# A change to a kernel

A Trainium2 kernel in raw Bass. Each change is traced through the code before it is run; then its result is given, and at the end why.

## The inputs

From the reference program:

~~~python
kernel_name = 'mk_gps_d1_gnn_r32_79edb9'
~~~

The reference program's inputs, by name, type and shape:

~~~text
x: float32 [3125, 256]
src: int32 [53125]
dst: int32 [53125]
L0_gnn_W: float32 [256, 256]
L0_gnn_b: float32 [256]
L0_gnn_gamma: float32 [256]
L0_gnn_beta: float32 [256]
L0_mix_w_qkv: float32 [256, 768]
L0_mix_b_qkv: float32 [768]
L0_mix_norm_g: float32 [256]
L0_mix_norm_b: float32 [256]
L0_mix_w_fc1: float32 [256, 768]
L0_mix_b_fc1: float32 [768]
L0_mix_w_fc2: float32 [768, 256]
L0_mix_b_fc2: float32 [256]
L0_ffn_Wr: float32 [256, 8]
L0_ffn_br: float32 [8]
L0_ffn_ln_g: float32 [8, 256]
L0_ffn_ln_b: float32 [8, 256]
L0_ffn_W1: float32 [8, 256, 1024]
L0_ffn_b1: float32 [8, 1024]
L0_ffn_W2: float32 [8, 1024, 256]
L0_ffn_b2: float32 [8, 256]
~~~

## The kernel

This version passes the check below. Parts that the changes do not touch are left out, as marked.

~~~python
from contextlib import ExitStack, contextmanager
import concourse.bass as bass
from concourse import mybir
F32 = mybir.dt.float32
BF16 = mybir.dt.bfloat16
F16 = mybir.dt.float16
I32 = mybir.dt.int32
U32 = mybir.dt.uint32
ALU = mybir.AluOpType
ACT = mybir.ActivationFunctionType
AX_X = mybir.AxisListType.X
RMAX = bass.bass_isa.ReduceOp.max
P = 128
EPS = 1e-5
CHUNK = 5
GT = 8
UP = 256.0
PARTS = ((0, 0), (0, 1), (1, 0))
SLOTS = 4
def held(eng, passed, sem, value):
    eng.wait_ge(sem, value)
    if not isinstance(value, int):
        eng.sem_inc(passed, 1)
class Chain:
    def __init__(self, eng, sem, passed):
        self.eng, self.sem, self.passed = eng, sem, passed
        self.base = 0
        self.n = 0
    def __call__(self, ins):
        ins.then_inc(self.sem, 1)
        self.n += 1
        held(self.eng, self.passed, self.sem, self.base + self.n)
    @contextmanager
    def loop(self, trips, per):
        start = self.n
        with self.eng.Fori(0, trips) as i:
            self.base, self.n = i * per + start, 0
            yield i
            assert self.n == per, (self.n, per)
        self.base, self.n = 0, start + trips * per
def gps_layer(nc, x, src, dst, gW, gb, ggamma, gbeta, wqkv, bqkv, ng, nb, wfc1, bfc1, wfc2, bfc2,
              Wr, br, lng, lnb, W1, b1, W2, b2, out):
    N, D = x.shape
    NE = src.shape[0]
    E, _, H = W1.shape
    HID = wfc1.shape[1]
    K = D // P
    KM = HID // P
    KH = H // P
    T = -(-N // P)
    LAST = N - (T - 1) * P
    NC = T // CHUNK
    G = -(-NE // (P * GT))
    EG = P * GT
    EL = NE - (G - 1) * EG
    EROW, EREM = EL // GT, EL % GT
    HI = 32
    PAD_DST = P * HI + P - 1
    TOPK = 2
    HD = 64
    SCALE = float(HD) ** -0.5
    W = TOPK * N // P + E
    WC = K * H + KH * D
    EARLY = 1
    assert T == NC * CHUNK and D == K * P and 2 * T + 2 == G and G % SLOTS == 0 and G // 2 == T + 1
    table = nc.dram_tensor("h_table", (T * P, D), F32).ap()
    slots = nc.dram_tensor("slot_rows", ((W + 1) * P, D), F32).ap()
    yrows = nc.dram_tensor("expert_rows", (W * P, D), F32).ap()
    with ExitStack() as ctx:
        ctx.enter_context(nc.allow_non_contiguous_dma("index lists of eight edges a partition"))
        def sb(name, shape, dt=F32):
            return ctx.enter_context(nc.sbuf_tensor(name, shape, dt))
        def sem(name):
            return ctx.enter_context(nc.semaphore(name))
        wall = sb("wall", [P, E * WC])
        acc = sb("acc", [P, T + 1, D])
        xn = sb("xn", [P, T, D])
        cursor = [EARLY * WC]
        def room(cols):
            a = cursor[0]
            cursor[0] += cols
            assert cursor[0] <= E * WC
            return wall[:, a:a + cols]
# ... lines 84 to 112 left out
        NV = 2 * K + KM + K + 2 * E * K + E * KH
# ... lines 114 to 121 left out
        ident = sb("ident", [P, P])
# ... lines 123 to 127 left out
        before = sb("before", [P, P])
        ones = sb("ones", [P, P])
        zeros = room(512)
        gb_b = sb("gb_b", [P, D])
        gg_b = sb("gg_b", [P, D])
        gbe_b = sb("gbe_b", [P, D])
        wr_s = sb("wr_s", [P, K, E])
        br_s = sb("br_s", [1, E])
# ... lines 136 to 146 left out
        wide_f = sb("wide_f", [P, 1])
# ... lines 148 to 151 left out
        dinv = sb("dinv", [P, T])
        st = sb("st", [P, T, 6])
        small = sb("small", [P, 4, T])
        mean = sb("mean", [P, T])
        var = sb("var", [P, T])
        std = sb("std", [P, T])
        rstd = sb("rstd", [P, T])
        x2s = sb("x2s", [P, CHUNK, D])
        xre = sb("xre", [P, CHUNK, D])
        x2T = sb("x2T", [P, K, P])
        lg = sb("lg", [P, T, E])
        pr = sb("pr", [P, T, E])
        m1 = sb("m1", [P, T, E])
# ... lines 165 to 183 left out
        def late(cols):
            a = c2[0]
            c2[0] += cols
            assert c2[0] <= (T + 1) * D
            return acc_flat[:, a:a + cols]
# ... lines 189 to 199 left out
        bank = [ctx.enter_context(nc.psum_tensor(f"bank{i}", [P, 512], F32)) for i in range(8)]
        w1e = wall[:, :].rearrange("p (e c) -> p e c", e=E)
        wpair = wall[:, :].bitcast(F16).rearrange("p (n h) -> p n h", h=2)
        NFC = (K * HID + KM * D) // 1024
        CC = 1024
        split_hi = [xre[:, 2 * b:2 * b + 2, :].rearrange("p u d -> p (u d)").bitcast(F16) for b in range(2)]
        passed = sem("passed")
        cleared = sem("cleared")
        iotas = sem("iotas")
# ... lines 209 to 217 left out
        dve_step = sem("dve_step")
# ... lines 219 to 224 left out
        var_ready = sem("var_ready")
        std_ready = sem("std_ready")
# ... lines 227 to 257 left out
        aggregated = sem("aggregated")
# ... lines 259 to 266 left out
        fc1_lo = sem("fc1_lo")
        fc2_ps = sem("fc2_ps")
        mix_added = sem("mix_added")
        xre_in = sem("xre_in")
        xre_used = sem("xre_used")
        x2_ready = sem("x2_ready")
        x2T_ps = sem("x2T_ps")
        x2T_ready = sem("x2T_ready")
        lg_ps = sem("lg_ps")
        lg_ready = sem("lg_ready")
        rt_dve = sem("routing_dve")
        rt_act = sem("routing_act")
        rt_pe = sem("routing_pe")
        pos_ready = sem("pos_ready")
# ... lines 281 to 299 left out
        picked = [sem(f"picked{c}") for c in range(NC)]
        out_ready = sem("out_ready")
        out_stored = sem("out_stored")
        NW = 5
        block = ctx.enter_context(nc.Block())
        @block.sync
        def _(sp):
            sp.wait_ge(cleared, 4)
            sp.dma_start(xn[:, 0:T - 1, :], x[0:(T - 1) * P, :].rearrange("(t p) d -> p t d", p=P)).then_inc(x_in, 16)
            sp.dma_start(xn[0:LAST, T - 1, :], x[(T - 1) * P:N, :]).then_inc(x_in, 16)
            for buf, vec in ((dst_i, dst), (src_i[:, :], src)):
                v = buf[:, 0:G * GT].rearrange("p (g j) -> p g j", j=GT)
                sp.dma_start(v[:, 0:G - 1, :], vec[0:(G - 1) * EG].rearrange("(g p j) -> p g j", p=P, j=GT)).then_inc(edges_in, 16)
                sp.dma_start(v[0:EROW, G - 1, :], vec[(G - 1) * EG:(G - 1) * EG + EROW * GT].rearrange("(p j) -> p j", j=GT)).then_inc(edges_in, 16)
                sp.dma_start(v[EROW:EROW + 1, G - 1, 0:EREM], vec[NE - EREM:NE].rearrange("(p j) -> p j", p=1)).then_inc(edges_in, 16)
            sp.dma_start(gW_s, gW.rearrange("(k p) n -> p k n", p=P)).then_inc(weights_in, 16)
            sp.dma_start(wqkv_s, wqkv.rearrange("(k p) n -> p k n", p=P)).then_inc(weights_in, 16)
            sp.dma_start(wfc1_s, wfc1.rearrange("(k p) n -> p k n", p=P)).then_inc(weights_in, 16)
            sp.dma_start(wfc2_s, wfc2.rearrange("(k p) n -> p k n", p=P)).then_inc(weights_in, 16)
            sp.dma_start(wr_s[:, :, :], Wr.rearrange("(k p) n -> p k n", p=P)).then_inc(weights_in, 16)
            def load_expert(e, done):
                sp.dma_start(w1e[:, e, 0:K * H].rearrange("p (k n) -> p k n", k=K),
                             W1[e].rearrange("(k p) n -> p k n", p=P)).then_inc(done, 16)
                sp.dma_start(w1e[:, e, K * H:WC].rearrange("p (k n) -> p k n", k=KH),
                             W2[e].rearrange("(k p) n -> p k n", p=P)).then_inc(done, 16)
            for e in range(EARLY):
                load_expert(e, early_in)
            sp.wait_ge(consts, 1)
            sp.dma_start(slots.rearrange("(w p) d -> p w d", p=P),
                         zeros[:, 0:D].unsqueeze(1).to_broadcast([P, W + 1, D])).then_inc(slots_zeroed, 16)
            for c in range(NC):
                sp.wait_ge(table_ready, c + 1)
                sp.dma_start(table[c * CHUNK * P:(c + 1) * CHUNK * P, :].rearrange("(t p) d -> p t d", p=P),
                             acc[:, c * CHUNK:(c + 1) * CHUNK, :]).then_inc(table_stored, 16)
            sp.wait_ge(aggregated, 1)
            sp.wait_ge(mix_added, T + 1)
            sp.wait_ge(idx_ready, G + 1)
            sp.wait_ge(slots_zeroed, 16)
            for e in range(EARLY, E):
                load_expert(e, late_in)
            for c in range(NC):
                if c:
                    sp.wait_ge(xre_used, c)
                a = c * CHUNK
                n = CHUNK if c < NC - 1 else CHUNK - 1
                sp.dma_start(xre[:, 0:n, :], x[a * P:(a + n) * P, :].rearrange("(t p) d -> p t d", p=P)).then_inc(xre_in, 16)
                if c == NC - 1:
                    sp.dma_start(xre[0:LAST, CHUNK - 1, :], x[(T - 1) * P:N, :]).then_inc(xre_in, 16)
            sp.wait_ge(rows_routed, 16 * TOPK * T)
            sp.sem_inc(xe_transposed, 1)
            with sp.Fori(0, W) as w:
                held(sp, passed, xe_transposed, w + 1)
                sp.dma_start(xe, slots[bass.ts(w, P), :]).then_inc(xe_in, 16)
                e = sp.value_load(tile_e[0:1, bass.ds(w, 1)], min_val=0, max_val=E - 1)
                held(sp, passed, y_ready, w + 1)
                sp.dma_start(b2t[:, w % 2, :], b2[e, :].partition_broadcast(P)).then_inc(bias_in, 16)
            sp.wait_ge(xe_transposed, W + 1)
            sp.dma_start(xe, slots[W * P:(W + 1) * P, :]).then_inc(xe_in, 16)
            for c in range(NC):
                a = c * CHUNK
                n = CHUNK if c < NC - 1 else CHUNK - 1
                sp.wait_ge(out_ready, c + 1)
                sp.dma_start(out[a * P:(a + n) * P, :].rearrange("(t p) d -> p t d", p=P), xn[:, a:a + n, :]).then_inc(out_stored, 16)
            sp.dma_start(out[(T - 1) * P:N, :], xn[0:LAST, T - 1, :]).then_inc(out_stored, 16)
            sp.wait_ge(out_stored, 16 * (NC + 1))
        @block.gpsimd
        def _(pool):
            g = nc.gpsimd
            g.memset(xn[:, T - 1, :], 0.0).then_inc(cleared, 1)
            g.memset(dst_i[:, (G - 1) * GT:], PAD_DST).then_inc(cleared, 1)
            g.memset(src_i[:, (G - 1) * GT:], 0).then_inc(cleared, 1)
            g.memset(xre[:, CHUNK - 1, :], 0.0).then_inc(cleared, 1)
            g.iota(iota_i, pattern=[[1, P]], base=0, channel_multiplier=0).then_inc(iotas, 1)
            g.iota(iotap_i[:, :], pattern=[[0, 1]], base=0, channel_multiplier=1).then_inc(iotas, 1)
            g.memset(acc[:, T, :], 0.0).then_inc(cleared, 1)
            pool.wait_ge(extremes, 1)
            g.partition_all_reduce(gall[:, :, :].rearrange("p a g -> p (a g)"), gm[:, :, :].rearrange("p a g -> p (a g)"), P, RMAX).then_inc(extremes_all, 1)
            pool.sem_inc(halves_summed, 2 * SLOTS)
            pool.wait_ge(edges_in, 96)
            g.tensor_copy(idx_s[0][:, :], src_i[:, 0:GT]).then_inc(idx_ready, 1)
            pool.wait_ge(table_stored, 16 * NC)
            def gather(g_, slot, turn_before):
                held(pool, passed, halves_summed, 2 * g_ + 2)
                held(pool, passed, idx_ready, g_ + 1)
                for j in range(GT):
                    g.indirect_dma_start(ring[:, slot * GT + j, :], None, table,
                                         bass.IndirectOffsetOnAxis(ap=idx_s[slot][:, j:j + 1].bitcast(U32), axis=0)).then_inc(gathered[slot], 16)
                    if j == GT // 2 - 1:
                        if turn_before is not None:
                            held(pool, passed, gathered[slot - 1], turn_before * (16 * GT))
                            pool.sem_inc(groups_ready, 1)
                        g.tensor_copy(idx_s[(slot + 1) % SLOTS][:, :], src_i[:, bass.ds((g_ + 1) * GT, GT)]).then_inc(idx_ready, 1)
            gather(0, 0, None)
            TURNS = (G - 1) // SLOTS
# ... lines 394 to 396 left out
            for g_ in range(SLOTS * TURNS + 1, G):
                gather(g_, g_ % SLOTS, TURNS + 1)
            pool.wait_ge(gathered[(G - 1) % SLOTS], G // SLOTS * (16 * GT))
            pool.sem_inc(groups_ready, 1)
            pool.wait_ge(windows_known, 1)
            wide = pool.value_load(wide_i[0:1, 0:1], min_val=0, max_val=1)
            with pool.If(wide):
                pool.wait_ge(groups_added, G + 1)
                g.dma_start(acc[:, 0:T, :], table.rearrange("(t p) d -> p t d", p=P)).then_inc(wide_reloaded, 16)
                pool.wait_ge(idx_ready, G + 1)
                pool.sem_inc(wide_summed, 1)
                with pool.Fori(0, G) as q:
                    held(pool, passed, wide_summed, q * T + 1)
                    g.tensor_copy(idx_s[0][:, :], src_i[:, bass.ds(q * GT, GT)]).then_inc(wide_idx, 1)
                    held(pool, passed, wide_idx, q + 1)
                    for j in range(GT):
                        g.indirect_dma_start(ring[:, j, :], None, table,
                                             bass.IndirectOffsetOnAxis(ap=idx_s[0][:, j:j + 1].bitcast(U32), axis=0)).then_inc(wide_gathered, 16)
            pool.wait_ge(pos_ready, 1)
            pool.wait_ge(slots_zeroed, 16)
            for t in range(T):
                n = P if t < T - 1 else LAST
                for j in range(TOPK):
                    g.indirect_dma_start(slots, bass.IndirectOffsetOnAxis(ap=pos_i[0:n, j, t:t + 1].bitcast(U32), axis=0),
                                         acc[0:n, t, :], None).then_inc(rows_routed, 16)
            with pool.Fori(0, W) as w:
                held(pool, passed, y_ready, w + (TOPK + 1))
                g.dma_start(yrows[bass.ts(w, P), :], ys).then_inc(y_stored, 16)
            pool.wait_ge(y_stored, 16 * W)
            for t in range(T):
                n = P if t < T - 1 else LAST
                for j, y in enumerate((y1, y2)):
                    g.indirect_dma_start(y[0:n, t, :], None, yrows,
                                         bass.IndirectOffsetOnAxis(ap=pos_i[0:n, j, t:t + 1].bitcast(U32), axis=0)).then_inc(picked[t // CHUNK], 16)
        @block.scalar
        def _(act):
# ... lines 433 to 437 left out
            act.dma_start(vrow[VB1:VB1 + E * KH, :], b1.rearrange("e (k p) -> (e k) p", p=P)).then_inc(vrows_in, 16)
            act.dma_start(bqkv_s[0:1, :], bqkv.unsqueeze(0)).then_inc(rows_in, 16)
            act.dma_start(bfc2_s[0:1, :], bfc2.unsqueeze(0)).then_inc(rows_in, 16)
            act.dma_start(br_s[:, :], br.unsqueeze(0)).then_inc(rows_in, 16)
            for buf, vec in ((gb_b, gb), (gg_b, ggamma), (gbe_b, gbeta)):
                act.dma_start(buf[:, :], vec.partition_broadcast(P)).then_inc(bcast_in, 16)
            act.wait_ge(vcol_ps, 1)
            s.activation(vcol[:, :], bank[7][:, 0:NV], ACT.Copy).then_inc(vcol_ok, 1)
            act.wait_ge(wT_ps, 1)
            s.activation(gWT, bank[6][:, :].rearrange("p (k n) -> p k n", k=K), ACT.Copy).then_inc(wT_ok, 1)
            act.wait_ge(wT_ps, 2)
            s.activation(wqT, bank[7][:, :].rearrange("p (k n) -> p k n", k=K), ACT.Copy).then_inc(wT_ok, 1)
            for c in range(NC):
                act.wait_ge(var_ready, c + 1)
                s.activation(std[:, c * CHUNK:(c + 1) * CHUNK], var[:, c * CHUNK:(c + 1) * CHUNK], ACT.Sqrt).then_inc(std_ready, 1)
            act.wait_ge(ln1_done, NC)
            act.wait_ge(cleared, 5)
            act.wait_ge(weights_in, 80)
            for c in range(NFC):
                a = slice(c * CC, (c + 1) * CC)
                if c:
                    act.wait_ge(fc_split, c)
                s.activation(wfc_hi[0], wfc[:, a], ACT.Copy, scale=UP).then_inc(fc_hi, 1)
                act.wait_ge(fc_lo, c + 1)
                s.activation(wfc_pair[:, a, 0], wfc_hi[0], ACT.Copy).then_inc(fc_split, 1)
            act.sem_inc(xs_used, 1)
            with act.Fori(0, T) as t:
                held(act, passed, xs_used, t + 1)
                s.activation(xs, xn[:, t, :], ACT.Copy).then_inc(xs_ready, 1)
                held(act, passed, xT_ps, t + 1)
                s.activation(xT_s, bank[2][:, 0:D].rearrange("p (k n) -> p k n", k=K), ACT.Copy).then_inc(xT_ready, 1)
                held(act, passed, h_ps, t + 1)
                s.activation(acc[:, t, :], bank[4][:, 0:D], ACT.Copy).then_inc(h_ready, 1)
            act.wait_ge(var_ready, NC + 1)
            s.activation(std[:, :], var[:, :], ACT.Sqrt).then_inc(std_ready, 1)
            act.wait_ge(sm_pe, 1)
# ... lines 474 to 486 left out
            with act.Fori(0, T) as t:
                s.activation(xs, xn[:, t, :], ACT.Copy).then_inc(xs_ready, 1)
                held(act, passed, xT_ps, t + (T + 1))
                s.activation(xT_s, bank[2][:, 0:D].rearrange("p (k n) -> p k n", k=K), ACT.Copy).then_inc(xT_ready, 1)
            act.wait_ge(var_ready, NC + 2)
            s.activation(std[:, :], var[:, :], ACT.Sqrt).then_inc(std_ready, 1)
            def mixer_activate(t):
                held(act, passed, fc1_ps, t + 1)
                held(act, passed, fc1_lo, t + 1)
                for m in range(KM):
                    ins = s.activation(h1_f[:, m * P:(m + 1) * P], bank[2 + m // 4][:, m % 4 * P:(m % 4 + 1) * P], ACT.Gelu,
                                       bias=vcol[:, VF1 + m:VF1 + m + 1], scale=1.0 / UP)
                ins.then_inc(fc1_act, 1)
                held(act, passed, fc1_act, t + 1)
            mixer_activate(0)
            s.activation(h1[0], h1_f, ACT.Copy).then_inc(fc1_hi, 1)
            with act.Fori(0, T - 1) as i:
                mixer_activate(i + 1)
                held(act, passed, fc2_ps, i + 1)
                s.activation(h1[0], h1_f, ACT.Copy).then_inc(fc1_hi, 1)
            for c in range(NC):
                for b in range(3):
                    act.wait_ge(var_ready, NC + 3 + 3 * c + b)
                    s.activation(std[:, 0:CHUNK], var[:, 0:CHUNK], ACT.Sqrt).then_inc(std_ready, 1)
                for u in range(CHUNK):
                    t = c * CHUNK + u
                    act.wait_ge(x2T_ps, t + 1)
                    s.activation(x2T[:, :, :], bank[2][:, 0:D].rearrange("p (k n) -> p k n", k=K), ACT.Copy).then_inc(x2T_ready, 1)
                    act.wait_ge(lg_ps, t + 1)
                    s.activation(lg[:, t, :], bank[4][:, 0:E], ACT.Copy).then_inc(lg_ready, 1)
            act.wait_ge(rt_dve, 1)
            s.activation(pr[:, :, :], lg[:, :, :], ACT.Exp).then_inc(rt_act, 1)
            act.wait_ge(early_in, 32 * EARLY)
            act.wait_ge(late_in, 32 * (E - EARLY))
            act.sem_inc(split_low, 1)
            with act.Fori(0, E * WC // CC // 2) as i:
                for b in range(2):
                    c = 2 * i + b
                    s.activation(split_hi[b], wall[:, bass.ts(c, CC)], ACT.Copy, scale=UP).then_inc(split_cast, 1)
                for b in range(2):
                    c = 2 * i + b
                    held(act, passed, split_low, c + 2)
                    s.activation(wpair[:, bass.ts(c, CC), 0], split_hi[b], ACT.Copy).then_inc(weights_split, 1)
                held(act, passed, weights_split, 2 * i + 2)
            b1_cols = vcol[:, VB1:VB1 + E * KH].rearrange("p (e k) -> p e k", k=KH)
            act.wait_ge(rows_routed, 16 * TOPK * T)
            act.sem_inc(hidden_lo, 1)
            def activate(w):
                e = act.value_load(tile_e[0:1, bass.ds(w, 1)], min_val=0, max_val=E - 1)
                s.activation(bcol, b1_cols[:, e, :], ACT.Copy).then_inc(act_step, 1)
                held(act, passed, act_step, w + 1)
                held(act, passed, up_done, w + 1)
                held(act, passed, hidden_lo, w + 1)
                for m in range(KH):
                    ins = s.activation(h_f[:, m * P:(m + 1) * P], bank[m // 4][:, m % 4 * P:(m % 4 + 1) * P], ACT.Gelu,
                                       bias=bcol[:, m:m + 1], scale=1.0 / UP)
                ins.then_inc(activated, 1)
                held(act, passed, activated, w + 1)
# ... lines 545 to 551 left out
        def _(pe):
            t_ = nc.tensor
            mm = t_.matmul
            def blocks(bk, n=K):
                return bank[bk][:, 0:n * P].rearrange("p (k n) -> p k n", k=n)
# ... lines 557 to 573 left out
            def histogram(b):
                for h in range(2):
                    held(pe, passed, onehot_made, 2 * b + h + 1)
                    for j in range(GT):
                        ins = mm(bank[1][:, HI:2 * HI], hot_lo[h][:, j, :], hot_hi[h][:, j, :], start=False, stop=False, skip_group_check=True)
                    ins.then_inc(onehot_used, 1)
# ... lines 580 to 633 left out
            def group(g):
                held(pe, passed, groups_ready, g + 1)
                held(pe, passed, groups_added, g + 1)
                half = GT // 2
                for h in range(2):
                    held(pe, passed, hot_ready, 2 * g + h + 1)
                    for j in range(half):
                        ins = mm(bank[0][:, 0:D], hot[h][:, j, :], ring[:, g % SLOTS * GT + (h * half + j), :],
                                 start=(h == 0 and j == 0), stop=(h == 1 and j == half - 1))
                    ins.then_inc(halves_summed, 1)
# ... lines 644 to 660 left out
            def mixer_up(t):
                held(pe, passed, hn_ready, t + 1)
                for k in range(K):
                    ins = t_.transpose(bank[4][:, k * P:(k + 1) * P], hn_s[:, k * P:(k + 1) * P], ident[:, :])
                ins.then_inc(hnT_ps, 1)
            def mixer_hidden(t):
                held(pe, passed, hnT_ready, t + 1)
                if not isinstance(t, int) or t > 0:
                    held(pe, passed, fc1_act, t)
                for m in range(KM):
                    n = 0
                    for k in range(K):
                        for wh, xh in PARTS:
                            n += 1
                            ins = mm(bank[2 + m // 4][:, m % 4 * P:(m % 4 + 1) * P], fc1_pair[:, k, m * P:(m + 1) * P, wh],
                                     hnT[xh][:, k * P:(k + 1) * P], start=(n == 1), stop=(n == K * len(PARTS)))
                ins.then_inc(fc1_ps, 1)
            def mixer_down(t):
                held(pe, passed, fc1_lo, t + 2)
                held(pe, passed, mix_added, t + 1)
                for m in range(KM):
                    for wh, xh in PARTS:
                        mm(bank[5][:, 0:D], h1[xh][:, m * P:(m + 1) * P], fc2_pair[:, m, :, wh], start=(m == 0 and wh == 0 and xh == 0), stop=False)
                mm(bank[5][:, 0:D], ones[0:1, :], bfc2_s[0:1, :], start=False, stop=True).then_inc(fc2_ps, 1)
# ... lines 685 to 710 left out
                            ins = mm(bank[0][:, 0:D], hot[j // (GT // 2)][:, j % (GT // 2), :], ring[:, j, :],
                                     start=(j == 0), stop=(j == GT - 1))
                        ins.then_inc(wide_summed, 1)
            for t in range(T):
                c, u = divmod(t, CHUNK)
                pe.wait_ge(x2_ready, c + 1)
                for k in range(K):
                    ins = t_.transpose(bank[2][:, k * P:(k + 1) * P], x2s[:, u, k * P:(k + 1) * P], ident[:, :])
                ins.then_inc(x2T_ps, 1)
                pe.wait_ge(x2T_ready, t + 1)
                if t:
                    pe.wait_ge(lg_ready, t)
                for k in range(K):
                    mm(bank[4][:, 0:E], x2T[:, k, :], wr_s[:, k, :], start=(k == 0), stop=False)
                mm(bank[4][:, 0:E], ones[0:1, :], br_s[:, :], start=False, stop=True).then_inc(lg_ps, 1)
            pe.wait_ge(rt_dve, 2)
            taken = tmpr.rearrange("p t e -> p (t e)")
            mm(bank[2][:, 0:T * E], before[:, :], taken, start=True, stop=True).then_inc(rt_pe, 1)
            mm(bank[3][:, 0:T * E], ones[:, :], taken, start=True, stop=True).then_inc(rt_pe, 1)
            def transpose_rows(w):
                held(pe, passed, xe_in, 16 * w + 16)
                for k in range(K):
                    ins = t_.transpose(bank[6][:, k * P:(k + 1) * P], xe[:, k * P:(k + 1) * P], ident[:, :])
                ins.then_inc(xe_transposed, 1)
# ... lines 735 to 749 left out
            def down(w):
                e = pe.value_load(tile_e[0:1, bass.ds(w, 1)], min_val=0, max_val=E - 1)
                held(pe, passed, hidden_lo, w + 2)
                held(pe, passed, y_ready, w + TOPK)
                n = 0
                for m in range(KH):
                    for wh, xh in PARTS:
                        n += 1
                        c = K * H + m * D
                        ins = mm(bank[7][:, 0:D], h_pair[xh][:, m * P:(m + 1) * P], pairs[:, e, c:c + D, wh],
                                 start=(n == 1), stop=(n == KH * len(PARTS)))
                ins.then_inc(down_done, 1)
# ... lines 762 to 771 left out
        def _(dve):
# ... lines 773 to 783 left out
            def statistics(n, inv_n=1.0 / D):
                me, ve, mo, vo = (st[:, 0:n, q] for q in (1, 2, 4, 5))
                v.tensor_tensor(small[:, 0, 0:n], me, mo, ALU.add)
                v.tensor_tensor(small[:, 1, 0:n], me, mo, ALU.subtract)
                step(v.tensor_tensor(small[:, 2, 0:n], ve, vo, ALU.add))
                v.tensor_scalar(mean[:, 0:n], small[:, 0, 0:n], 0.5, None, ALU.mult)
                v.scalar_tensor_tensor(small[:, 3, 0:n], small[:, 1, 0:n], 0.25, small[:, 1, 0:n], ALU.mult, ALU.mult)
                step(v.tensor_scalar(small[:, 2, 0:n], small[:, 2, 0:n], inv_n, EPS, ALU.mult, ALU.add))
                v.tensor_tensor(var[:, 0:n], small[:, 2, 0:n], small[:, 3, 0:n], ALU.add).then_inc(var_ready, 1)
            def normalise(dest, source, n):
                for u in range(n):
                    ins = v.tensor_scalar(dest[:, u, :], source[:, u, :], mean[:, u:u + 1], rstd[:, u:u + 1],
                                          ALU.subtract, ALU.mult)
                return ins
# ... lines 798 to 891 left out
            def window_hot(g, h):
                held(dve, passed, halves_summed, 2 * SLOTS + 2 * g + h - 1)
                v.tensor_tensor(hot[h], lo_f[:, g, h * (GT // 2):(h + 1) * (GT // 2)].unsqueeze(2).to_broadcast([P, GT // 2, P]),
                                iota_f[:, :].unsqueeze(1).to_broadcast([P, GT // 2, P]), ALU.is_equal).then_inc(hot_ready, 1)
            def window_hots(g):
                for h in range(2):
                    window_hot(g, h)
            def add_window(g):
                held(dve, passed, halves_summed, 2 * SLOTS + 2 * g + 2)
                held(dve, passed, groups_added, g + 1)
                b = dve.value_load(blk_i[0:1, bass.ds(g, 1)], min_val=0, max_val=T - 1)
                v.scalar_tensor_tensor(acc[:, b, :], bank[0][:, 0:D], mhi[:, bass.ds(g, 1)], acc[:, b, :], ALU.mult, ALU.add)
                v.scalar_tensor_tensor(acc[:, b + 1, :], bank[0][:, 0:D], mlo[:, bass.ds(g, 1)], acc[:, b + 1, :],
                                       ALU.mult, ALU.add).then_inc(groups_added, 1)
# ... lines 906 to 915 left out
            statistics(T)
            dve.wait_ge(std_ready, NC + 2)
            step(v.reciprocal(rstd[:, :], std[:, :]))
            def normal_tile(t):
                v.tensor_scalar(hn_s, xn[:, t, :], mean[:, bass.ds(t, 1)], rstd[:, bass.ds(t, 1)], ALU.subtract, ALU.mult).then_inc(hn_ready, 1)
            def split_tile(t, last=False):
                held(dve, passed, hnT_ps, t + 1)
                for k in range(K):
                    ins = v.tensor_scalar(hnT_f[:, k * P:(k + 1) * P], bank[4][:, k * P:(k + 1) * P],
                                          vcol[:, VNG + k:VNG + k + 1], vcol[:, VNB + k:VNB + k + 1], ALU.mult, ALU.add)
                step(ins)
                step(v.tensor_copy(hnT[0], hnT_f))
                v.tensor_tensor(hnT[1], hnT_f, hnT[0], ALU.subtract).then_inc(hnT_ready, 1)
            def low_hidden(t):
                held(dve, passed, fc1_hi, t + 1)
                v.tensor_tensor(h1[1], h1_f, h1[0], ALU.subtract).then_inc(fc1_lo, 1)
            def add_mixer(t):
                held(dve, passed, fc2_ps, t + 1)
                v.scalar_tensor_tensor(xn[:, t, :], bank[5][:, 0:D], 1.0 / UP, xn[:, t, :], ALU.mult, ALU.add).then_inc(mix_added, 1)
            dve.sem_inc(fc1_lo, 1)
            normal_tile(0)
            split_tile(0)
            normal_tile(1)
            split_tile(1)
            normal_tile(2)
            low_hidden(0)
            with step.loop(T - 3, 2) as i:
                add_window(i + T)
                window_hots(i + (T + 1))
                split_tile(i + 2)
# ... lines 946 to 966 left out
            with dve.If(wide):
                dve.wait_ge(wide_reloaded, 16)
                with dve.Fori(0, G) as q:
                    v.tensor_copy(shifted, dst_f[:, q, :]).then_inc(wide_shifted, 1)
                    with dve.Fori(0, T) as b:
# ... lines 972 to 977 left out
                        held(dve, passed, wide_summed, n + 2)
                        v.tensor_tensor(acc[:, b, :], acc[:, b, :], bank[0][:, 0:D], ALU.add).then_inc(wide_added, 1)
                        held(dve, passed, wide_added, n + 2)
                        v.tensor_scalar(shifted, shifted, -float(P), None, ALU.add).then_inc(wide_shifted, 1)
                    held(dve, passed, wide_shifted, q * (T + 1) + (T + 1))
            v.tensor_copy(wide_f[:, :], iotap[:, :]).then_inc(aggregated, 1)
            dve.wait_ge(groups_added, G + 1)
            dve.wait_ge(mix_added, T + 1)
            dve.wait_ge(bcast_in, 48)
            k = NC + 2
            for c in range(NC):
                a = slice(c * CHUNK, (c + 1) * CHUNK)
                z, xc = acc[:, a, :], xn[:, a, :]
                def wide(row):
                    return row[:, :].unsqueeze(1).to_broadcast([P, CHUNK, D])
                step(v.tensor_tensor(z, z, dinv[:, a].unsqueeze(2).to_broadcast([P, CHUNK, D]), ALU.mult))
                step(v.tensor_tensor(z, z, wide(gb_b), ALU.add))
                def layer_norm(dest, source, k):
                    for u in range(CHUNK):
                        ins = v.bn_stats(st[:, u, :], source[:, u, :])
                    step(ins)
                    statistics(CHUNK)
                    dve.wait_ge(std_ready, k)
                    step(v.reciprocal(rstd[:, 0:CHUNK], std[:, 0:CHUNK]))
                    return normalise(dest, source, CHUNK)
                k += 1
                step(layer_norm(z, z, k))
                step(v.tensor_tensor(z, z, wide(gg_b), ALU.mult))
                step(v.tensor_tensor(z, z, wide(gbe_b), ALU.add))
                step(v.scalar_tensor_tensor(xc, z, 0.0, xc, ALU.max, ALU.add))
                dve.wait_ge(xre_in, 16 * (c + 1) if c < NC - 1 else 16 * (NC + 1))
                v.tensor_tensor(xc, xc, xre[:, :, :], ALU.add).then_inc(xre_used, 1)
                dve.wait_ge(xre_used, c + 1)
                k += 1
                if c:
                    dve.wait_ge(x2T_ps, c * CHUNK)
                layer_norm(x2s, xc, k).then_inc(x2_ready, 1)
                dve.wait_ge(x2_ready, c + 1)
                k += 1
                step(layer_norm(z, x2s, k))
            dve.wait_ge(lg_ready, T)
            def per_tile(a):
                return a[:, :].unsqueeze(2).to_broadcast([P, T, E])
            io8 = iota_f[:, 0:E].unsqueeze(1).to_broadcast([P, T, E])
            step(v.tensor_reduce(r1[:, :], lg[:, :, :], AX_X, ALU.max))
            v.tensor_tensor(lg[:, :, :], lg[:, :, :], per_tile(r1), ALU.subtract).then_inc(rt_dve, 1)
            dve.wait_ge(rt_act, 1)
            step(v.tensor_reduce(r1[:, :], pr[:, :, :], AX_X, ALU.add))
            step(v.reciprocal(r1[:, :], r1[:, :]))
            step(v.tensor_tensor(pr[:, :, :], pr[:, :, :], per_tile(r1), ALU.mult))
            def largest(mask, top):
                step(v.tensor_reduce(top[:, :], pr[:, :, :], AX_X, ALU.max))
                step(v.tensor_tensor(tmpr, pr[:, :, :], per_tile(top), ALU.is_lt))
                step(v.scalar_tensor_tensor(tmpr, tmpr, float(E), io8, ALU.mult, ALU.add))
                step(v.tensor_reduce(r2[:, :], tmpr, AX_X, ALU.min))
                step(v.tensor_tensor(mask[:, :, :], io8, per_tile(r2), ALU.is_equal))
# ... lines 1034 to 1076 left out
            def expert_input(w):
                e = dve.value_load(tile_e[0:1, bass.ds(w, 1)], min_val=0, max_val=E - 1)
                v.tensor_copy(gcol[:, 0:K], lg_cols[:, e, :])
                step(v.tensor_copy(gcol[:, K:2 * K], lb_cols[:, e, :]))
                held(dve, passed, xe_transposed, w + 2)
                for dest in (xeT[0], xeT_f):
                    for q in range(K):
                        ins = v.tensor_scalar(dest[:, q * P:(q + 1) * P], bank[6][:, q * P:(q + 1) * P], gcol[:, q:q + 1],
                                              gcol[:, K + q:K + q + 1], ALU.mult, ALU.add)
                step(ins)
                v.tensor_tensor(xeT[1], xeT_f, xeT[0], ALU.subtract).then_inc(xeT_ready, 1)
            def low_part(w):
                held(dve, passed, hidden_hi, w + 1)
                v.tensor_tensor(h_pair[1], h_f, h_pair[0], ALU.subtract).then_inc(hidden_lo, 1)
            def finish_tile(w, first=False):
                held(dve, passed, down_done, w + 1)
                held(dve, passed, bias_in, 16 * w + 16)
                if not first:
                    held(dve, passed, y_stored, 16 * w)
                v.scalar_tensor_tensor(ys, bank[7][:, 0:D], 1.0 / UP, b2t[:, w % 2, :], ALU.mult, ALU.add).then_inc(y_ready, 1)
# ... lines 1097 to 1116 left out
INS = ['x', 'src', 'dst', 'L0_gnn_W', 'L0_gnn_b', 'L0_gnn_gamma', 'L0_gnn_beta', 'L0_mix_w_qkv', 'L0_mix_b_qkv',
       'L0_mix_norm_g', 'L0_mix_norm_b', 'L0_mix_w_fc1', 'L0_mix_b_fc1', 'L0_mix_w_fc2', 'L0_mix_b_fc2',
       'L0_ffn_Wr', 'L0_ffn_br', 'L0_ffn_ln_g', 'L0_ffn_ln_b', 'L0_ffn_W1', 'L0_ffn_b1', 'L0_ffn_W2', 'L0_ffn_b2']
def kernel(**inputs):
# ... lines 1121 to 1125 left out
    for name in INS:
        a = np.ascontiguousarray(inputs[name])
        arrays[f"in_{name}"] = a
        args.append(nc.dram_tensor(f"in_{name}", a.shape, mybir.dt.from_np(a.dtype), kind="ExternalInput").ap())
    args.append(nc.dram_tensor("out_x", inputs["x"].shape, F32, kind="ExternalOutput").ap())
# ... lines 1131 to 1134 left out
~~~

## The check

Each version is built for the chip and then run in the instruction-level simulator with its race detector on. The run must end, and the outputs must be finite and agree with the reference within bounds. A version can fail by a data race, a semaphore race, a deadlock, NaN or inf, wrong values, a read of memory that it has not written, or a refusal by the build. The simulator fills memory that was never written with NaN and refuses most reads of bytes that still belong to an earlier tile. The race detector takes semaphore waits and drains, with what follows from them, as order. Queue order serves between TensorE's matmuls and transposes, except in the row-tile case below; on another engine it does not order a compute instruction's write after an earlier compute instruction's read, whatever the distance. It also counts as data races, when nothing orders them, two engines on one PSUM bank and 32-partition quadrant, reads included; two matmuls from different row tiles of one tiling mode into one bank and quadrant; and two Pool instructions in which different Q7 cores both read or both write the same 16 partitions, the cores being counted from each operand's start partition. A wait on an engine's compute instruction covers its earlier compute instructions. Most reads of SBUF or PSUM bytes last written under another tensor's name are refused, padding included.

## Change 1, to the kernel above

~~~diff
--- before.py
+++ after.py
@@ -157,8 +157,15 @@
         std = sb("std", [P, T])
         rstd = sb("rstd", [P, T])
         x2s = sb("x2s", [P, CHUNK, D])
-        xre = sb("xre", [P, CHUNK, D])
-        x2T = sb("x2T", [P, K, P])
+        xtile = sb("xtile", [P, 2, D])
+        x2T = sb("x2T", [P, CHUNK * K, P])
+        mean2 = sb("mean2", [P, T])
+        raw2 = sb("raw2", [P, T])
+        var_b = sb("var_b", [P, T])
+        std_b = sb("std_b", [P, T])
+        scale2 = sb("scale2", [P, T])
+        bias2 = sb("bias2", [P, T])
+        scale3 = sb("scale3", [P, T])
         lg = sb("lg", [P, T, E])
         pr = sb("pr", [P, T, E])
         m1 = sb("m1", [P, T, E])
@@ -202,7 +209,7 @@
         wpair = wall[:, :].bitcast(F16).rearrange("p (n h) -> p n h", h=2)
         NFC = (K * HID + KM * D) // 1024
         CC = 1024
-        split_hi = [xre[:, 2 * b:2 * b + 2, :].rearrange("p u d -> p (u d)").bitcast(F16) for b in range(2)]
+        split_hi = [x2T[:, 4 * b:4 * b + 4, :].rearrange("p u d -> p (u d)").bitcast(F16) for b in range(2)]
         passed = sem("passed")
         cleared = sem("cleared")
         iotas = sem("iotas")
@@ -267,13 +274,14 @@
         fc1_lo = sem("fc1_lo")
         fc2_ps = sem("fc2_ps")
         mix_added = sem("mix_added")
-        xre_in = sem("xre_in")
-        xre_used = sem("xre_used")
+        xtile_in = sem("xtile_in")
         x2_ready = sem("x2_ready")
         x2T_ps = sem("x2T_ps")
         x2T_ready = sem("x2T_ready")
         lg_ps = sem("lg_ps")
         lg_ready = sem("lg_ready")
+        scale3_ready = sem("scale3_ready")
+        x3_ready = sem("x3_ready")
         rt_dve = sem("routing_dve")
         rt_act = sem("routing_act")
         rt_pe = sem("routing_pe")
@@ -300,11 +308,10 @@
         picked = [sem(f"picked{c}") for c in range(NC)]
         out_ready = sem("out_ready")
         out_stored = sem("out_stored")
-        NW = 5
         block = ctx.enter_context(nc.Block())
         @block.sync
         def _(sp):
-            sp.wait_ge(cleared, 4)
+            sp.wait_ge(cleared, 3)
             sp.dma_start(xn[:, 0:T - 1, :], x[0:(T - 1) * P, :].rearrange("(t p) d -> p t d", p=P)).then_inc(x_in, 16)
             sp.dma_start(xn[0:LAST, T - 1, :], x[(T - 1) * P:N, :]).then_inc(x_in, 16)
             for buf, vec in ((dst_i, dst), (src_i[:, :], src)):
@@ -331,20 +338,20 @@
                 sp.wait_ge(table_ready, c + 1)
                 sp.dma_start(table[c * CHUNK * P:(c + 1) * CHUNK * P, :].rearrange("(t p) d -> p t d", p=P),
                              acc[:, c * CHUNK:(c + 1) * CHUNK, :]).then_inc(table_stored, 16)
+            sp.dma_start(xtile[:, 0, :], x[0:P, :]).then_inc(xtile_in, 16)
+            with sp.Fori(0, T - 2) as t:
+                held(sp, passed, xtile_in, 16 * t + 16)
+                held(sp, passed, mix_added, t + 1)
+                sp.dma_start(xtile[:, (t + 1) % 2, :], x[bass.ds((t + 1) * P, P), :]).then_inc(xtile_in, 16)
+            sp.wait_ge(xtile_in, 16 * (T - 1))
+            sp.wait_ge(mix_added, T - 1)
+            sp.dma_start(xtile[0:LAST, (T - 1) % 2, :], x[(T - 1) * P:N, :]).then_inc(xtile_in, 16)
             sp.wait_ge(aggregated, 1)
             sp.wait_ge(mix_added, T + 1)
             sp.wait_ge(idx_ready, G + 1)
             sp.wait_ge(slots_zeroed, 16)
             for e in range(EARLY, E):
                 load_expert(e, late_in)
-            for c in range(NC):
-                if c:
-                    sp.wait_ge(xre_used, c)
-                a = c * CHUNK
-                n = CHUNK if c < NC - 1 else CHUNK - 1
-                sp.dma_start(xre[:, 0:n, :], x[a * P:(a + n) * P, :].rearrange("(t p) d -> p t d", p=P)).then_inc(xre_in, 16)
-                if c == NC - 1:
-                    sp.dma_start(xre[0:LAST, CHUNK - 1, :], x[(T - 1) * P:N, :]).then_inc(xre_in, 16)
             sp.wait_ge(rows_routed, 16 * TOPK * T)
             sp.sem_inc(xe_transposed, 1)
             with sp.Fori(0, W) as w:
@@ -368,7 +375,6 @@
             g.memset(xn[:, T - 1, :], 0.0).then_inc(cleared, 1)
             g.memset(dst_i[:, (G - 1) * GT:], PAD_DST).then_inc(cleared, 1)
             g.memset(src_i[:, (G - 1) * GT:], 0).then_inc(cleared, 1)
-            g.memset(xre[:, CHUNK - 1, :], 0.0).then_inc(cleared, 1)
             g.iota(iota_i, pattern=[[1, P]], base=0, channel_multiplier=0).then_inc(iotas, 1)
             g.iota(iotap_i[:, :], pattern=[[0, 1]], base=0, channel_multiplier=1).then_inc(iotas, 1)
             g.memset(acc[:, T, :], 0.0).then_inc(cleared, 1)
@@ -412,6 +418,7 @@
                     for j in range(GT):
                         g.indirect_dma_start(ring[:, j, :], None, table,
                                              bass.IndirectOffsetOnAxis(ap=idx_s[0][:, j:j + 1].bitcast(U32), axis=0)).then_inc(wide_gathered, 16)
+            pool.wait_ge(x3_ready, NC)
             pool.wait_ge(pos_ready, 1)
             pool.wait_ge(slots_zeroed, 16)
             for t in range(T):
@@ -451,7 +458,7 @@
                 act.wait_ge(var_ready, c + 1)
                 s.activation(std[:, c * CHUNK:(c + 1) * CHUNK], var[:, c * CHUNK:(c + 1) * CHUNK], ACT.Sqrt).then_inc(std_ready, 1)
             act.wait_ge(ln1_done, NC)
-            act.wait_ge(cleared, 5)
+            act.wait_ge(cleared, 4)
             act.wait_ge(weights_in, 80)
             for c in range(NFC):
                 a = slice(c * CC, (c + 1) * CC)
@@ -504,16 +511,33 @@
                 mixer_activate(i + 1)
                 held(act, passed, fc2_ps, i + 1)
                 s.activation(h1[0], h1_f, ACT.Copy).then_inc(fc1_hi, 1)
+            act.wait_ge(var_ready, NC + 3)
+            s.activation(std[:, :], var[:, :], ACT.Sqrt).then_inc(std_ready, 1)
             for c in range(NC):
-                for b in range(3):
-                    act.wait_ge(var_ready, NC + 3 + 3 * c + b)
-                    s.activation(std[:, 0:CHUNK], var[:, 0:CHUNK], ACT.Sqrt).then_inc(std_ready, 1)
+                a = slice(c * CHUNK, (c + 1) * CHUNK)
+                act.wait_ge(var_ready, NC + 4 + 2 * c)
+                s.activation(std[:, a], var[:, a], ACT.Sqrt).then_inc(std_ready, 1)
+                act.wait_ge(var_ready, NC + 5 + 2 * c)
+                s.activation(std_b[:, a], var_b[:, a], ACT.Sqrt).then_inc(std_ready, 1)
+                if c:
+                    act.wait_ge(x3_ready, c)
                 for u in range(CHUNK):
                     t = c * CHUNK + u
-                    act.wait_ge(x2T_ps, t + 1)
-                    s.activation(x2T[:, :, :], bank[2][:, 0:D].rearrange("p (k n) -> p k n", k=K), ACT.Copy).then_inc(x2T_ready, 1)
-                    act.wait_ge(lg_ps, t + 1)
-                    s.activation(lg[:, t, :], bank[4][:, 0:E], ACT.Copy).then_inc(lg_ready, 1)
+                    ins = s.activation(x2s[:, u, :], xn[:, t, :], ACT.Identity, bias=bias2[:, t:t + 1], scale=scale2[:, t:t + 1])
+                ins.then_inc(x2_ready, 1)
+                act.wait_ge(x2T_ps, c + 1)
+                for k0, bk in ((0, 2), (4, 3), (8, 5)):
+                    n = min(4, CHUNK * K - k0)
+                    ins = s.activation(x2T[:, k0:k0 + n, :], bank[bk][:, 0:n * P].rearrange("p (k n) -> p k n", k=n), ACT.Copy)
+                ins.then_inc(x2T_ready, 1)
+                act.wait_ge(x2_ready, c + 1)
+                act.wait_ge(scale3_ready, c + 1)
+                for u in range(CHUNK):
+                    t = c * CHUNK + u
+                    ins = s.activation(acc[:, t, :], x2s[:, u, :], ACT.Copy, scale=scale3[:, t:t + 1])
+                ins.then_inc(x3_ready, 1)
+                act.wait_ge(lg_ps, c + 1)
+                s.activation(lg[:, a, :], bank[4][:, 0:CHUNK * E].rearrange("p (t e) -> p t e", t=CHUNK), ACT.Copy).then_inc(lg_ready, 1)
             act.wait_ge(rt_dve, 1)
             s.activation(pr[:, :, :], lg[:, :, :], ACT.Exp).then_inc(rt_act, 1)
             act.wait_ge(early_in, 32 * EARLY)
@@ -711,18 +735,20 @@
                             ins = mm(bank[0][:, 0:D], hot[j // (GT // 2)][:, j % (GT // 2), :], ring[:, j, :],
                                      start=(j == 0), stop=(j == GT - 1))
                         ins.then_inc(wide_summed, 1)
-            for t in range(T):
-                c, u = divmod(t, CHUNK)
+            for c in range(NC):
                 pe.wait_ge(x2_ready, c + 1)
-                for k in range(K):
-                    ins = t_.transpose(bank[2][:, k * P:(k + 1) * P], x2s[:, u, k * P:(k + 1) * P], ident[:, :])
+                for i in range(CHUNK * K):
+                    u, k = divmod(i, K)
+                    ins = t_.transpose(bank[(2, 3, 5)[i // 4]][:, i % 4 * P:(i % 4 + 1) * P], x2s[:, u, k * P:(k + 1) * P], ident[:, :])
                 ins.then_inc(x2T_ps, 1)
-                pe.wait_ge(x2T_ready, t + 1)
-                if t:
-                    pe.wait_ge(lg_ready, t)
-                for k in range(K):
-                    mm(bank[4][:, 0:E], x2T[:, k, :], wr_s[:, k, :], start=(k == 0), stop=False)
-                mm(bank[4][:, 0:E], ones[0:1, :], br_s[:, :], start=False, stop=True).then_inc(lg_ps, 1)
+                pe.wait_ge(x2T_ready, c + 1)
+                if c:
+                    pe.wait_ge(lg_ready, c)
+                for u in range(CHUNK):
+                    for k in range(K):
+                        mm(bank[4][:, u * E:(u + 1) * E], x2T[:, u * K + k, :], wr_s[:, k, :], start=(k == 0), stop=False)
+                    ins = mm(bank[4][:, u * E:(u + 1) * E], ones[0:1, :], br_s[:, :], start=False, stop=True)
+                ins.then_inc(lg_ps, 1)
             pe.wait_ge(rt_dve, 2)
             taken = tmpr.rearrange("p t e -> p (t e)")
             mm(bank[2][:, 0:T * E], before[:, :], taken, start=True, stop=True).then_inc(rt_pe, 1)
@@ -931,7 +957,9 @@
                 v.tensor_tensor(h1[1], h1_f, h1[0], ALU.subtract).then_inc(fc1_lo, 1)
             def add_mixer(t):
                 held(dve, passed, fc2_ps, t + 1)
-                v.scalar_tensor_tensor(xn[:, t, :], bank[5][:, 0:D], 1.0 / UP, xn[:, t, :], ALU.mult, ALU.add).then_inc(mix_added, 1)
+                step(v.scalar_tensor_tensor(xn[:, t, :], bank[5][:, 0:D], 1.0 / UP, xn[:, t, :], ALU.mult, ALU.add))
+                held(dve, passed, xtile_in, 16 * t + 16)
+                v.tensor_tensor(xn[:, t, :], xn[:, t, :], xtile[:, t % 2, :], ALU.add).then_inc(mix_added, 1)
             dve.sem_inc(fc1_lo, 1)
             normal_tile(0)
             split_tile(0)
@@ -939,7 +967,7 @@
             split_tile(1)
             normal_tile(2)
             low_hidden(0)
-            with step.loop(T - 3, 2) as i:
+            with step.loop(T - 3, 3) as i:
                 add_window(i + T)
                 window_hots(i + (T + 1))
                 split_tile(i + 2)
@@ -984,38 +1012,65 @@
             dve.wait_ge(groups_added, G + 1)
             dve.wait_ge(mix_added, T + 1)
             dve.wait_ge(bcast_in, 48)
-            k = NC + 2
-            for c in range(NC):
+            with dve.Fori(0, NC) as c:
+                for u in range(CHUNK):
+                    t = c * CHUNK + u
+                    v.scalar_tensor_tensor(acc[:, t, :], acc[:, t, :], dinv[:, bass.ds(t, 1)], gb_b[:, :], ALU.mult, ALU.add)
+            step(v.memset(wide_f[:, :], 0.0))
+            with dve.Fori(0, NC) as c:
+                for u in range(CHUNK):
+                    t = c * CHUNK + u
+                    v.bn_stats(st[:, t, :], acc[:, t, :])
+            step(v.memset(wide_f[:, :], 0.0))
+            statistics(T)
+            dve.wait_ge(std_ready, NC + 3)
+            step(v.reciprocal(rstd[:, :], std[:, :]))
+            def graph_branch(c):
+                tiles = range(c * CHUNK, (c + 1) * CHUNK)
+                for t in tiles:
+                    ins = v.scalar_tensor_tensor(acc[:, t, :], acc[:, t, :], mean[:, t:t + 1], gg_b[:, :], ALU.subtract, ALU.mult)
+                step(ins)
+                for t in tiles:
+                    ins = v.scalar_tensor_tensor(acc[:, t, :], acc[:, t, :], rstd[:, t:t + 1], gbe_b[:, :], ALU.mult, ALU.add)
+                step(ins)
                 a = slice(c * CHUNK, (c + 1) * CHUNK)
-                z, xc = acc[:, a, :], xn[:, a, :]
-                def wide(row):
-                    return row[:, :].unsqueeze(1).to_broadcast([P, CHUNK, D])
-                step(v.tensor_tensor(z, z, dinv[:, a].unsqueeze(2).to_broadcast([P, CHUNK, D]), ALU.mult))
-                step(v.tensor_tensor(z, z, wide(gb_b), ALU.add))
-                def layer_norm(dest, source, k):
-                    for u in range(CHUNK):
-                        ins = v.bn_stats(st[:, u, :], source[:, u, :])
-                    step(ins)
-                    statistics(CHUNK)
-                    dve.wait_ge(std_ready, k)
-                    step(v.reciprocal(rstd[:, 0:CHUNK], std[:, 0:CHUNK]))
-                    return normalise(dest, source, CHUNK)
-                k += 1
-                step(layer_norm(z, z, k))
-                step(v.tensor_tensor(z, z, wide(gg_b), ALU.mult))
-                step(v.tensor_tensor(z, z, wide(gbe_b), ALU.add))
-                step(v.scalar_tensor_tensor(xc, z, 0.0, xc, ALU.max, ALU.add))
-                dve.wait_ge(xre_in, 16 * (c + 1) if c < NC - 1 else 16 * (NC + 1))
-                v.tensor_tensor(xc, xc, xre[:, :, :], ALU.add).then_inc(xre_used, 1)
-                dve.wait_ge(xre_used, c + 1)
-                k += 1
-                if c:
-                    dve.wait_ge(x2T_ps, c * CHUNK)
-                layer_norm(x2s, xc, k).then_inc(x2_ready, 1)
-                dve.wait_ge(x2_ready, c + 1)
-                k += 1
-                step(layer_norm(z, x2s, k))
-            dve.wait_ge(lg_ready, T)
+                step(v.scalar_tensor_tensor(xn[:, a, :], acc[:, a, :], 0.0, xn[:, a, :], ALU.max, ALU.add))
+            def second_statistics(c):
+                a = slice(c * CHUNK, (c + 1) * CHUNK)
+                for t in range(c * CHUNK, (c + 1) * CHUNK):
+                    ins = v.bn_stats(st[:, t, :], xn[:, t, :])
+                step(ins)
+                me, ve, mo, vo = (st[:, a, q] for q in (1, 2, 4, 5))
+                v.tensor_tensor(small[:, 0, a], me, mo, ALU.add)
+                v.tensor_tensor(small[:, 1, a], me, mo, ALU.subtract)
+                step(v.tensor_tensor(small[:, 2, a], ve, vo, ALU.add))
+                v.tensor_scalar(mean2[:, a], small[:, 0, a], 0.5, None, ALU.mult)
+                step(v.scalar_tensor_tensor(small[:, 3, a], small[:, 1, a], 0.25, small[:, 1, a], ALU.mult, ALU.mult))
+                step(v.scalar_tensor_tensor(raw2[:, a], small[:, 2, a], 1.0 / D, small[:, 3, a], ALU.mult, ALU.add))
+                v.tensor_scalar(var[:, a], raw2[:, a], EPS, None, ALU.add).then_inc(var_ready, 1)
+            def second_scales(c):
+                a = slice(c * CHUNK, (c + 1) * CHUNK)
+                dve.wait_ge(std_ready, NC + 4 + 2 * c)
+                step(v.reciprocal(scale2[:, a], std[:, a]))
+                v.scalar_tensor_tensor(bias2[:, a], mean2[:, a], -1.0, scale2[:, a], ALU.mult, ALU.mult)
+                step(v.tensor_tensor(raw2[:, a], raw2[:, a], scale2[:, a], ALU.mult))
+                step(v.tensor_tensor(raw2[:, a], raw2[:, a], scale2[:, a], ALU.mult))
+                v.tensor_scalar(var_b[:, a], raw2[:, a], EPS, None, ALU.add).then_inc(var_ready, 1)
+            def third_scales(c):
+                a = slice(c * CHUNK, (c + 1) * CHUNK)
+                dve.wait_ge(std_ready, NC + 5 + 2 * c)
+                v.reciprocal(scale3[:, a], std_b[:, a]).then_inc(scale3_ready, 1)
+            graph_branch(0)
+            second_statistics(0)
+            for c in range(1, NC):
+                graph_branch(c)
+                second_scales(c - 1)
+                second_statistics(c)
+                third_scales(c - 1)
+            second_scales(NC - 1)
+            third_scales(NC - 1)
+            dve.wait_ge(lg_ready, NC)
+            dve.wait_ge(x3_ready, NC)
             def per_tile(a):
                 return a[:, :].unsqueeze(2).to_broadcast([P, T, E])
             io8 = iota_f[:, 0:E].unsqueeze(1).to_broadcast([P, T, E])
~~~

### Trace

1. Hunks in order.
 - Allocations: `xre` leaves; `xtile` [P,2,D] enters; `x2T` grows to CHUNK*K blocks; seven [P,T] tensors are new.
 - `split_hi` moves from `xre` to `x2T`.
 - Semaphores: `xtile_in`, `scale3_ready`, `x3_ready` replace `xre_in`, `xre_used`; `NW` goes.
 - sync: `cleared` 4 becomes 3; the `xtile` loop comes in; the `xre` loads go.
 - gpsimd: the `xre` memset goes; a wait on `x3_ready` is added.
 - scalar: `cleared` 5 becomes 4; the per-chunk loop is rewritten (x2s, x2T, acc, lg).
 - tensor: transposes go to banks 2, 3, 5; logits go to bank 4 by chunk.
 - vector: `add_mixer` gets a step and adds x; loop count 2 becomes 3; the norm code is rewritten.

2. Shapes. `(2, 3, 5)[i // 4]` needs CHUNK*K ≤ 12, so K is at most 2; the `split_hi` slice 4:8 of x2T then needs K = 2 (10 blocks), D = 256. T is a multiple of 5 with (2T+2)%4 = 0, so T is odd. `split_hi[b]` is 4*128 fp32 = 1024 fp16 = CC. Space: -5120 for `xre`, +2048 `xtile`, +4096 `x2T`, +28T bytes; about 1.7 KiB net at T = 25. The total cannot be formed.

3. `cleared`. Pool's memsets are now xn, dst_i, src_i, then acc: four. SP needs the first three, ACT all four. The pattern matches the old one with one taken out. Any wait in an omitted line is unseen.

4. `xtile` on SP. Tile 0 goes to slot 0. Trip t waits `xtile_in` 16t+16, so only one load is in flight, then `mix_added` t+1. PE waits `held(pe, passed, mix_added, t + 1)` and the end waits T+1, so the count carries one credit: t+1 means tiles 0..t-1 are added. Trip 0 fills slot 1; trip 1 needs tile 0 added and overwrites slot 0; trip T-3 loads T-2 after T-4 was read. The last load waits `mix_added` T-1, so tile T-3 is added and slot (T-1)%2 is free. DVE waits 16t+16 for tile t; increments come one DMA at a time, so no partial count can satisfy it.

5. Last tile padding. Only 0:LAST is loaded; the other rows of slot 0 hold tile T-3, an even tile written under the same name. They are finite stale x rows. Scatters and output use 0:LAST or `acc[0:n, ...]`. Pad rows already held the mixer's nonzero bias result before, so routing must exclude them in an omitted part. No NaN arises here.

6. Does SP now block something it must feed? The loop sits after the table stores; the mixer needs nothing that SP issues later. Late weights wait for `mix_added` T+1 as before. No cycle.

7. `add_mixer`. The PSUM add is stepped, then the xtile add increments `mix_added`, so PE rewrites bank 5 only afterwards. Does `step.loop(T - 3, 3)` count right? `split_tile` gives two steps and one `add_mixer` gives the third. The call itself is in omitted lines, but the schedule (`normal_tile(2)`, `low_hidden(0)` ahead) fits one per trip.

8. DVE first loops. `acc*dinv+gb` tile by tile, then `step(v.memset(wide_f...))`. A wait on that memset covers all earlier DVE work, so bn_stats reads settled acc; the second memset does the same for `st`. The fresh reads are of `gb_b` (`bcast_in` 48) and acc (`groups_added` G+1). mean, rstd and `st` are overwritten after the `mix_added` T+1 wait covers their readers.

9. Is `wide_f` itself safe? `v.tensor_copy(wide_f[:, :], iotap[:, :]).then_inc(aggregated, 1)` precedes the first memset, and no DVE wait between them names `aggregated`; `groups_added`, `mix_added` and `bcast_in` concern earlier work. This is a write after a write on one in-order engine. The check's stated same-engine refusal is of a write after an earlier read; neither instruction reads `wide_f`, and the value is a mere marker. The Trainium skill describes VectorE's stale read-after-write, not writes landing out of order. T full tile instructions lie between the two. It remains an open risk, not a shown fault.

10. `var_ready` counts. Previous NC+2; `statistics(T)` gives NC+3. DVE then runs stats(0) NC+4, scales(0) NC+5, stats(1) NC+6, scales(1) NC+7, and so on. ACT waits NC+4+2c and NC+5+2c; its replies raise `std_ready` to the same numbers, which `second_scales` and `third_scales` await. ACT's `scale3_ready` c+1 needs third_scales(c), issued after graph_branch(c+1), scales(c), stats(c+1): none awaits anything from ACT past NC+5+2c. The last trip has no c+1 work. No hang.

11. Small tensors. `raw2` is rewritten after its `var` reader, through the `std_ready` round trip. `mean2` and `small` are separated by steps. `bias2` is covered by the `var_b` increment before ACT reads it. Algebra: x2 has zero mean and variance raw/(raw+EPS); `scale3` = 1/sqrt(that+EPS), so the third norm is only a scaling. graph_branch: (z-mean)*gg, then *rstd+gbe; the product commutes per partition.

12. ACT chunk loop. Writing x2s for c waits `x3_ready` c (its own former reads) and has already waited `x2T_ps` c (PE's reads). Reading x2s back for acc waits `x2_ready` c+1. x2T for c+1 follows `lg_ps` c+1. acc's DVE reads in graph_branch(c) were stepped before. Per-partition scale and bias pointers are legal: the Trainium skill's ScalarE page lists [128,1] pointer scale and bias operands. Whether Copy takes a pointer scale is not ruled out there; only function handling differs.

13. PE and banks. Transposes of c+1 wait `x2_ready` c+2, and PE has waited `x2T_ready` c+1, so banks 2, 3, 5 are drained. Bank 5's former DVE reader is covered through `mix_added`, `var_ready` and `x2_ready`. Bank 4 waits `lg_ready` c. In bank 4 each start clears bits over the whole bank, by the Trainium skill's PSUM page, yet group u has closed before u+1 starts and data stays. PE's next transposes wait `x2_ready` c+2, which ACT raises only after reading bank 4, so that read overlaps no PE work; DVE touches no PSUM here.

14. Afterwards. DVE waits `lg_ready` NC and `x3_ready` NC; Pool waits `x3_ready` NC before scattering acc. `split_hi` overwrites x2T after `lg_ps` NC, seen by ACT itself, under the same tensor name. x2T's bytes 4:8 are all written first.

15. Weighing: no printed line yields a certain fault. The riskiest new access is x2s rewritten by ACT, closed by `act.wait_ge(x3_ready, c)` with the earlier `x2T_ps` wait. The remaining doubt is the `wide_f` double write (a data race if counted) and omitted lines. Forecast: it should pass.

Verdict before the run: it passes the check (chance of passing: 71 in 100).

### Result

The version failed with a data race.

~~~text
RaceCondition: Single-core race (core 0)
WRITE(wide_f) without proper synchronization with prior op WRITE(wide_f) which is DVE instruction #719, but this WRITE is only synchronized with DVE instructions through #718.
Prior Instruction I-3718 : DVE TensorCopy out=[dt.float32@wide_f_set:[[1, 128], [1, 1]]] in=[dt.float32@iotap_set:[[1, 128], [1, 1]]]  update:S[aggregated]++1
Current Instruction I-3795 : DVE Memset out=[dt.float32@wide_f_set:[[1, 128], [1, 1]]] mode=Const constant=0  update:S[dve_step]++1
~~~

## Trying a fix

Step 9 found this pair. DVE TensorCopy I-3718, #719, writes `wide_f` and raises `aggregated`; the change's first Memset, I-3795, rewrites it with synchronization only through #718. DVE must await `aggregated` 1 beforehand; the second memset already follows a `step`.

~~~diff
--- before.py
+++ after.py
@@ -1013,4 +1013,5 @@
             dve.wait_ge(mix_added, T + 1)
             dve.wait_ge(bcast_in, 48)
+            dve.wait_ge(aggregated, 1)
             with dve.Fori(0, NC) as c:
                 for u in range(CHUNK):
~~~

The copy raises `aggregated` itself, so the new wait orders #719 before the first memset and cannot deadlock: the copy precedes it on DVE and waits on nothing later. No space or step count changes. The printed norm, transpose and scatter handshakes hold on a recount. The remaining risk is a second fault that the early stop hid, likely only in left-out aliases or in numerical bounds. Chance of passing: 85 in 100.

The patched version passed the check.

The run confirms that the one added wait closes the reported race and that no second fault shows in the check; it was not run on a chip. The patch cures the fault with real order and keeps the whole change. It stands before the first `Fori`, so that loop's start also waits for the copy, though only the memset needs it.

## Why change 1 failed

The deciding rule comes from the check: waits and drains, with what follows from them, give order, and among compute instructions queue order serves only between TensorE's matmuls and transposes, and there not between different row tiles of one tiling mode in one bank and quadrant. The check's text names a write after an earlier read on another engine; the message shows that a write after an earlier write is refused there too. Before the change, no printed line wrote `wide_f` after the copy.

On a chip harm is improbable: the Trainium skill's VectorE page measures stale same-engine reads after writes, and full-width instructions stand between these two writes. No printed line reads `wide_f` after them; lines are left out.

The trace in hindsight. Step 9 found the exact pair and noted that no wait names `aggregated`, then closed it as "an open risk, not a shown fault". It took the check's sentence about a write after an earlier read as the limit of same-engine races, and leaned on the distance of the tile instructions, which gives no order. Step 15 ranked the `x2s` rewrite, which was properly ordered, as the riskiest access, repeated the `wide_f` doubt after it, and forecast a pass.

Step 8 said that a wait on the memset covers all earlier work, which is right, but did not ask whether the memset itself may write there. Step 5 left the routing of the pad rows to an omitted part, which the printed lines cannot settle; the patched version keeps `xtile` and those rows unchanged and passes, so they were not the fault.

To carry over. When an instruction is added, even only as a marker to wait on, check that a wait or a drain, or what follows from one, orders its output bytes after their earlier writes and reads, since the checker does not take DVE queue order for either.
